# A change to a kernel

A Trainium2 kernel in raw Bass. Each change is traced through the code before it is run; then its result is given, and at the end why.

## The inputs

The reference program's inputs, by name, type and shape:

~~~text
dense_ctx: float32 [512, 16]
ids: int32 [512, 39]
tbl_0: float32 [125000, 16]
tbl_1: float32 [125000, 16]
tbl_2: float32 [125000, 16]
tbl_3: float32 [12500, 16]
tbl_4: float32 [12500, 16]
tbl_5: float32 [12500, 16]
tbl_6: float32 [125000, 16]
tbl_7: float32 [12500, 16]
tbl_8: float32 [125000, 16]
tbl_9: float32 [12500, 16]
tbl_10: float32 [1250, 16]
tbl_11: float32 [12500, 16]
tbl_12: float32 [125000, 16]
tbl_13: float32 [1000, 16]
tbl_14: float32 [12500, 16]
tbl_15: float32 [125000, 16]
tbl_16: float32 [12500, 16]
tbl_17: float32 [125000, 16]
tbl_18: float32 [125000, 16]
tbl_19: float32 [125000, 16]
tbl_20: float32 [125000, 16]
tbl_21: float32 [125000, 16]
tbl_22: float32 [125000, 16]
tbl_23: float32 [125000, 16]
tbl_24: float32 [1250, 16]
tbl_25: float32 [1000, 16]
tbl_26: float32 [1250, 16]
tbl_27: float32 [1000, 16]
tbl_28: float32 [1000, 16]
tbl_29: float32 [12500, 16]
tbl_30: float32 [12500, 16]
tbl_31: float32 [1000, 16]
tbl_32: float32 [1000, 16]
tbl_33: float32 [1000, 16]
tbl_34: float32 [1250, 16]
tbl_35: float32 [1000, 16]
tbl_36: float32 [1000, 16]
tbl_37: float32 [1000, 16]
tbl_38: float32 [12500, 16]
W_top1: float32 [400, 512]
b_top1: float32 [512]
W_top2: float32 [512, 256]
b_top2: float32 [256]
W_top3: float32 [256, 1]
L0_rec_W0: float32 [128, 1521]
L0_rec_b0: float32 [128]
L0_rec_W1: float32 [128, 4992]
L0_rec_b1: float32 [128]
L0_rec_W2: float32 [128, 4992]
L0_rec_b2: float32 [128]
~~~

## The kernel

This version passes the check below.

~~~python
from contextlib import ExitStack
import concourse.bass as bass
from concourse import mybir
B, F, D, H = 512, 39, 16, 128
P = 128
COLS = 512
TILES_PER_GROUP = COLS // P
GROUPS = B * D // COLS
TILES = GROUPS * TILES_PER_GROUP
GB = COLS // D
TB = P // D
GROUP_ROWS = GB * F
GATHERS = -(-GROUP_ROWS // P)
ROW_PARTS = -(-GROUP_ROWS // GATHERS)
SLOT_ROWS = ROW_PARTS * GATHERS
J1 = F + 1
COPIES = P // F
PAIRS = COPIES * F
BLOCKS = -(-(F // 2 + 1) // COPIES)
REP_ROWS = PAIRS + BLOCKS - 1
UNITS = COLS // H
CHUNKS = -(-F // UNITS)
WIDTH = [min(UNITS, F - UNITS * c) for c in range(CHUNKS)]
T_BANKS = 5
ACT_CHUNKS = [0, 1, 3, 5, 7, 9]
DVE_CHUNKS = [c for c in range(CHUNKS) if c not in ACT_CHUNKS]
NA, ND = len(ACT_CHUNKS), len(DVE_CHUNKS)
SLOTS = F - ND * UNITS + 1
SLOT = {c: UNITS * i for i, c in enumerate(ACT_CHUNKS)}
PARTNER = dict(zip(DVE_CHUNKS, ACT_CHUNKS))
B1_SLOT = SLOTS - 1
HALF = SLOTS // 2
LEFT = (HALF, 6, 3, 2)
BEHIND = 2
SECOND_SLOTS = 3
SLOT_USES = (BLOCKS - 1) // SECOND_SLOTS
RED = 4
X0_LOADS = COPIES + 1
W2_LOADS = [(0, SLOTS), (SLOTS, F)]
SPLIT_J = 30
W2_PIECES = [(0, 6), (6, 12), (12, SLOTS), (SLOTS, SPLIT_J)]
SPLIT_G_SLOTS = 3
SMALL_LOADS = 7 + TILES_PER_GROUP
WARM_UP = (5, 3, 0, 2)
WT1_LOADS = 3
PIECES = [(0, 3), (3, 4)]
TOP1, TOP2 = 512, 256
M1, M2 = TOP1 // P, TOP2 // P
FORM_AT = [6 + 4 * b for b in range(BLOCKS)]
PAIR_AT = [p + 5 for p in FORM_AT]
X0T_AT = 8
AHEAD = 2
GATHERS_EARLY = 3
GATHERS_AT = (3, 1, 3, 0)
G_AT = 2
G_COPY_AT = 5
BIAS_AT = 5
X1_LO_AT = 36
X1_LO_LAST_AT = 2
Z0_AT = 4
SUM_AT = (1, 3, 5, 7)
def tower_program(nc, ids, starts, table, dense_t, pair_a, pair_b, w1, w2, b0, b1, b2,
                  top1, top_b1, top2, top_b2, top3, identity, sample_mask, out):
    f32, f32r, i32 = mybir.dt.float32, mybir.dt.float32r, mybir.dt.int32
    ALU = mybir.AluOpType
    ACT = mybir.ActivationFunctionType
    AX = mybir.AxisListType
    ctx = ExitStack()
    with ctx:
        def sb(name, shape, dt=f32):
            return ctx.enter_context(nc.sbuf_tensor(name, shape, dt))
        def pb(name, shape):
            return ctx.enter_context(nc.psum_tensor(name, shape, f32))
        def sem(name):
            return ctx.enter_context(nc.semaphore(name))
        ids_all = sb("ids_all", [ROW_PARTS, GROUPS * GATHERS], i32)
        table_at = sb("table_at", [ROW_PARTS, GATHERS], i32)
        idx = sb("idx", [ROW_PARTS, GATHERS], i32)
        emb = sb("emb", [ROW_PARTS, GATHERS * D])
        emb_dram = nc.dram_tensor("emb_scratch", (GROUPS * ROW_PARTS, GATHERS * D), f32, kind="Internal").ap()
        rep = sb("rep", [REP_ROWS, COLS])
        shared = sb("shared", [P, 4, COLS])
        first = shared[0:PAIRS, SECOND_SLOTS, :]
        second = shared[0:PAIRS, 0:SECOND_SLOTS, :]
        x0t = sb("x0t", [P, TILES_PER_GROUP, J1])
        diag = sb("diag", [P, TILES_PER_GROUP, J1, TB])
        pairs = sb("pairs", [PAIRS, 2, COLS])
        x1 = sb("x1", [P, COLS])
        x1_hi = sb("x1_hi", [P, COLS], f32r)
        x1_lo = sb("x1_lo", [P, COLS], f32r)
        prod = sb("prod", [P, TILES_PER_GROUP, SLOTS, H])
        x2 = sb("x2", [P, 2, H])
        G = sb("G", [P, J1, B])
        w1_hi = sb("w1_hi", [P, F * H], f32r)
        w1_lo = sb("w1_lo", [P, F * H], f32r)
        w_pair = sb("w_pair", [PAIRS, BLOCKS * H])
        ident = sb("ident", [F, F])
        mask = sb("mask", [P, TB])
        z0 = sb("z0", [P, B])
        bias = sb("bias", [P, 2 + M1 + M2])
        bias16 = sb("bias16", [P, 1])
        wt1 = shared
        dense = sb("dense", [D, B])
        w3 = sb("w3", [P, M2])
        flat_g = G[:, :, :].rearrange("p j b -> p (j b)")
        w1_raw = flat_g[:, 0:F * H]
        at = F * H
        pair_a_raw = flat_g[0:PAIRS, at:at + BLOCKS * H]
        at += BLOCKS * H
        pair_b_raw = flat_g[0:PAIRS, at:at + BLOCKS * H]
        at = SPLIT_J * H
        w2_hi, w2_lo = w1_hi[:, 0:at], w1_lo[:, 0:at]
        g_hi = [w1_hi[:, at:at + B], w1_hi[:, at + B:at + 2 * B], x1_hi[:, :]]
        g_lo = [w1_lo[:, at:at + B], w1_lo[:, at + B:at + 2 * B], x1_lo[:, :]]
        flat_p = prod[:, :, :, :].rearrange("p a j h -> p (a j h)")
        w2_raw = flat_p[:, 0:F * H]
        at = F * H
        wt2 = flat_p[:, at:at + M1 * TOP2].rearrange("p (c n) -> p c n", c=M1)
        at += M1 * TOP2
        h1 = flat_p[:, at:at + M1 * B].rearrange("p (c n) -> p c n", c=M1)
        at += M1 * B
        h2 = flat_p[:, at:at + M2 * B].rearrange("p (c n) -> p c n", c=M2)
        at += M2 * B
        z2 = flat_p[:, at:at + B]
        y = flat_p[0:1, at + B:at + 2 * B]
        t_bank = [pb(f"t_bank{i}", [P, COLS]) for i in range(T_BANKS)]
        x0t_bank = pb("x0t_bank", [P, COLS])
        x1_bank = pb("x1_bank", [P, COLS])
        small_bank = pb("small_bank", [P, COLS])
        h1_bank = [x1_bank, x0t_bank, t_bank[2], t_bank[3]]
        h2_bank = [t_bank[1], t_bank[4]]
        g_psum = small_bank[:, 0:TB * J1].rearrange("p (j b) -> p j b", b=TB)
        x0t_psum = x0t_bank[:, 0:TILES_PER_GROUP * F].rearrange("p (s f) -> p s f", f=F)
        ids_loaded = sem("ids_loaded")
        w_loaded = sem("w_loaded")
        small_loaded = sem("small_loaded")
        ones_set = sem("ones_set")
        bias16_ready = sem("bias16_ready")
        index_ready = sem("index_ready")
        gathered = sem("gathered")
        emb_stored = sem("emb_stored")
        w_split_hi = sem("w_split_hi")
        w_split_lo = sem("w_split_lo")
        w_pair_ready = sem("w_pair_ready")
        x0_loaded = sem("x0_loaded")
        first_ready = sem("first_ready")
        second_ready = [sem(f"second_ready{i}") for i in range(SECOND_SLOTS)]
        x0t_mm = sem("x0t_mm")
        x0t_ready = sem("x0t_ready")
        pair_ready = sem("pair_ready")
        pair_mm = sem("pair_mm")
        x1_ready = sem("x1_ready")
        x1_hi_ready = sem("x1_hi_ready")
        x1_lo_ready = sem("x1_lo_ready")
        z0_ready = sem("z0_ready")
        t_mm = sem("t_mm")
        act_scaled = sem("act_scaled")
        dve_scaled = sem("dve_scaled")
        summed = sem("summed")
        folded = [sem(f"folded{i}") for i in range(TILES_PER_GROUP)]
        last_folded = sem("last_folded")
        diag_ready = sem("diag_ready")
        g_mm = sem("g_mm")
        g_copied = sem("g_copied")
        w2_loaded = [sem(f"w2_loaded{i}") for i in range(len(W2_LOADS))]
        w2_hi_ready = sem("w2_hi_ready")
        w2_lo_ready = sem("w2_lo_ready")
        g_hi_ready = sem("g_hi_ready")
        g_lo_ready = sem("g_lo_ready")
        z2_mm = sem("z2_mm")
        z2_ready = sem("z2_ready")
        wt1_loaded = sem("wt1_loaded")
        wt2_loaded = sem("wt2_loaded")
        top_mm = sem("top_mm")
        h_ready = sem("h_ready")
        y_ready = sem("y_ready")
        y_stored = sem("y_stored")
        block = ctx.enter_context(nc.Block())
        def scaled_before(t, c):
            tile, chunk = (t, c - T_BANKS) if c >= T_BANKS else (t - 1, c - T_BANKS + CHUNKS)
            if chunk in ACT_CHUNKS:
                return act_scaled, tile * NA + (ACT_CHUNKS.index(chunk) + 1)
            return dve_scaled, tile * ND + (DVE_CHUNKS.index(chunk) + 1)
        @block.sync
        def _(sp):
            sp.dma_start(ids_all[:, :], ids).then_inc(ids_loaded, 16)
            sp.dma_start(table_at[:, :], starts).then_inc(ids_loaded, 16)
            sp.dma_start(pair_a_raw, pair_a).then_inc(w_loaded, 16)
            sp.dma_start(pair_b_raw, pair_b).then_inc(w_loaded, 16)
            sp.dma_start(w1_raw, w1).then_inc(w_loaded, 16)
            for slot in range(TILES_PER_GROUP):
                sp.dma_start(prod[:, slot, B1_SLOT, :], b1.to_broadcast([P, H])).then_inc(small_loaded, 16)
            sp.dma_start(mask[:, :], sample_mask).then_inc(small_loaded, 16)
            sp.dma_start(ident[:, :], identity).then_inc(small_loaded, 16)
            sp.dma_start(bias[:, 0:1], b0).then_inc(small_loaded, 16)
            sp.dma_start(bias[:, 1:2], b2).then_inc(small_loaded, 16)
            sp.dma_start(bias[:, 2:2 + M1], top_b1).then_inc(small_loaded, 16)
            sp.dma_start(bias[:, 2 + M1:], top_b2).then_inc(small_loaded, 16)
            sp.dma_start(w3[:, :], top3).then_inc(small_loaded, 16)
            emb_rows = emb_dram.rearrange("p (i d) -> (p i) d", d=D)
            def store_rows(g):
                sp.wait_ge(gathered, (g + 1) * (16 * GATHERS))
                sp.dma_start(emb_dram[bass.ds(g * ROW_PARTS, ROW_PARTS), :], emb[:, :]).then_inc(emb_stored, 16)
            def load_x0(g, at_once):
                sp.wait_ge(emb_stored, (g + 1) * 16)
                src = emb_rows[bass.ds(g * SLOT_ROWS, GROUP_ROWS), :].rearrange("(b f) d -> f b d", f=F)
                for row in range(0, REP_ROWS, F):
                    n = min(F, REP_ROWS - row)
                    if row == 0 or at_once:
                        sp.dma_start(rep[row:row + n, :].rearrange("f (b d) -> f b d", d=D), src[0:n]).then_inc(x0_loaded, 16)
                    else:
                        if row == F:
                            sp.wait_ge(x0_loaded, g * (16 * X0_LOADS) + 16)
                        sp.dma_start(rep[row:row + n, :], rep[0:n, :]).then_inc(x0_loaded, 16)
            def factors(g):
                sp.wait_ge(x0_loaded, (g + 1) * (16 * X0_LOADS))
                for i in range(COPIES):
                    row = -i * BLOCKS % F
                    sp.dma_start(shared[i * F:(i + 1) * F, SECOND_SLOTS, :], rep[row:row + F, :]).then_inc(first_ready, 16)
                for b in range(1, BLOCKS):
                    if b > SECOND_SLOTS:
                        sp.wait_ge(pair_ready, g * BLOCKS + (b + 1 - SECOND_SLOTS))
                    k = (b - 1) % SECOND_SLOTS
                    sp.dma_start(second[:, k, :], rep[b:b + PAIRS, :]).then_inc(second_ready[k], 16)
            store_rows(0)
            load_x0(0, at_once=True)
            factors(0)
            def next_group(g, at_once):
                sp.wait_ge(pair_ready, g * BLOCKS)
                sp.wait_ge(x0t_mm, g)
                store_rows(g)
                load_x0(g, at_once)
                factors(g)
            next_group(1, at_once=True)
            with sp.Fori(2, GROUPS) as g:
                next_group(g, at_once=False)
            sp.wait_ge(pair_ready, GROUPS * BLOCKS)
            sp.dma_start(wt1[:, 0:3, :], top1[0:3 * P, :].rearrange("(c p) n -> p c n", p=P)).then_inc(wt1_loaded, 16)
            sp.dma_start(wt1[0:D, 3, :], top1[3 * P:, :]).then_inc(wt1_loaded, 16)
            sp.dma_start(dense[:, :], dense_t).then_inc(wt1_loaded, 16)
            for i, (a, b) in enumerate(W2_LOADS):
                sp.wait_ge(summed, (TILES - TILES_PER_GROUP + i + 1) * RED)
                sp.dma_start(w2_raw[:, a * H:b * H], w2[:, a * H:b * H]).then_inc(w2_loaded[i], 16)
            sp.wait_ge(summed, TILES * RED)
            sp.dma_start(wt2, top2.rearrange("(c p) n -> p c n", p=P)).then_inc(wt2_loaded, 16)
            sp.wait_ge(y_ready, 1)
            sp.dma_start(out.rearrange("b o -> o b"), y).then_inc(y_stored, 16)
            sp.wait_ge(y_stored, 16)
        @block.gpsimd
        def _(pool):
            pool.memset(x0t[:, :, :], 1.0).then_inc(ones_set, 1)
            pool.wait_ge(ids_loaded, 16 * 2)
            def index(g, first=False):
                if not first:
                    pool.wait_ge(gathered, g * (16 * GATHERS))
                pool.tensor_tensor(idx[:, :], ids_all[:, bass.ds(g * GATHERS, GATHERS)], table_at[:, :],
                                   ALU.add).then_inc(index_ready, 1)
                pool.wait_ge(index_ready, g + 1)
                if not first:
                    pool.wait_ge(emb_stored, g * 16)
            def gather(i):
                pool.indirect_dma_start(
                    out=emb[:, i * D:(i + 1) * D], out_offset=None, in_=table,
                    in_offset=bass.IndirectOffsetOnAxis(ap=idx[:, i:i + 1], axis=0),
                ).then_inc(gathered, 16)
            def diagonal(t, slot, first):
                pool.wait_ge(x0t_ready, t + 1)
                if not first:
                    pool.wait_ge(g_mm, t - TILES_PER_GROUP + 1)
                pool.tensor_tensor(
                    diag[:, slot, :, :],
                    x0t[:, slot, :].unsqueeze(2).to_broadcast([P, J1, TB]),
                    mask[:, :].unsqueeze(1).to_broadcast([P, J1, TB]), ALU.mult).then_inc(diag_ready, 1)
            def scaled(t):
                pool.wait_ge(act_scaled, (t + 1) * NA)
                pool.wait_ge(dve_scaled, (t + 1) * ND)
            def fold(slot):
                pool.dma_start(prod[:, slot, 0:HALF, :].rearrange("p j h -> p (j h)"),
                               prod[:, slot, HALF:, :].rearrange("p j h -> p (j h)"),
                               accum_op=ALU.add).then_inc(folded[slot], 16)
            for g in range(AHEAD):
                index(g, first=g == 0)
                for i in range(GATHERS):
                    gather(i)
            pool.wait_ge(small_loaded, 16 * SMALL_LOADS)
            index(AHEAD)
            for i in range(GATHERS_EARLY):
                gather(i)
            def group(g, first=False, gathers=True, early=True):
                for s in range(TILES_PER_GROUP):
                    t = g * TILES_PER_GROUP + s
                    if early and s == TILES_PER_GROUP - 1:
                        index(g + AHEAD + 1)
                    fold_before = not (first and s == 0)
                    if fold_before:
                        scaled(t - 1)
                    diagonal(t, s, first)
                    if fold_before:
                        fold((s - 1) % TILES_PER_GROUP)
                    if gathers:
                        begin = GATHERS_EARLY + sum(GATHERS_AT[:s])
                        for i in range(begin, begin + GATHERS_AT[s]):
                            gather(i)
                    if early and s == TILES_PER_GROUP - 1:
                        for i in range(GATHERS_EARLY):
                            gather(i)
            group(0, first=True)
            with pool.Fori(1, GROUPS - AHEAD - 1) as g:
                group(g)
            group(GROUPS - AHEAD - 1, early=False)
            group(GROUPS - AHEAD, gathers=False, early=False)
            group(GROUPS - 1, gathers=False, early=False)
        @block.tensor
        def _(pe):
            def pair_product(g, b):
                pe.wait_ge(pair_ready, g * BLOCKS + (b + 1))
                if b == 0 and not (isinstance(g, int) and g == 0):
                    pe.wait_ge(x1_ready, g)
                pe.matmul(x1_bank[:, :], w_pair[:, b * H:(b + 1) * H], pairs[:, b % 2, :],
                          start=b == 0, stop=b == BLOCKS - 1).then_inc(pair_mm, 1)
            def transpose_x0(g, first):
                if first:
                    pe.wait_ge(x0_loaded, 16 * X0_LOADS)
                for s in range(TILES_PER_GROUP):
                    mm = pe.transpose(x0t_psum[:, s, :], rep[0:F, s * P:(s + 1) * P], ident[:, :])
                mm.then_inc(x0t_mm, 1)
            def g_product(t, slot):
                pe.wait_ge(summed, (t + 1) * RED)
                pe.wait_ge(diag_ready, t + 1)
                if not (isinstance(t, int) and t == 0):
                    pe.wait_ge(g_copied, t)
                pe.matmul(small_bank[:, 0:TB * J1], x2[:, slot % 2, :],
                          diag[:, slot, :, :].rearrange("p j b -> p (j b)"),
                          start=True, stop=True).then_inc(g_mm, 1)
            def t_chunk(t, s, c, first_tile, then_x0t):
                if then_x0t is not None:
                    pe.wait_ge(x0_loaded, (then_x0t + 1) * (16 * X0_LOADS))
                    pe.wait_ge(x0t_ready, then_x0t * TILES_PER_GROUP)
                if not (first_tile and c < T_BANKS):
                    pe.wait_ge(*scaled_before(t, c))
                cols = slice(c * COLS, c * COLS + WIDTH[c] * H)
                acc = t_bank[c % T_BANKS][:, 0:WIDTH[c] * H]
                hi, lo = x1_hi[:, s * P:(s + 1) * P], x1_lo[:, s * P:(s + 1) * P]
                pe.matmul(acc, hi, w1_hi[:, cols], start=True, stop=False)
                pe.matmul(acc, hi, w1_lo[:, cols], start=False, stop=False)
                pe.matmul(acc, lo, w1_hi[:, cols], start=False, stop=True).then_inc(t_mm, 1)
            def group(g, first=False, last=False):
                for s in range(TILES_PER_GROUP):
                    t = g * TILES_PER_GROUP + s
                    pe.wait_ge(x1_lo_ready, g * len(PIECES) + (1 if s < 3 else 2))
                    for c in range(CHUNKS):
                        p = s * CHUNKS + c
                        t_chunk(t, s, c, first and s == 0, g + 1 if p == X0T_AT and not last else None)
                        if c == G_AT and not (first and s <= BEHIND):
                            g_product(t - BEHIND - 1, (s - BEHIND - 1) % TILES_PER_GROUP)
                        if not last:
                            if p == X0T_AT:
                                transpose_x0(g + 1, False)
                            if p in PAIR_AT:
                                pair_product(g + 1, PAIR_AT.index(p))
            def warm_up(n):
                for _ in range(n):
                    pe.matmul(t_bank[T_BANKS - 1][:, :], w_pair[:, 0:P], w_pair[:, 0:COLS], start=True, stop=True)
            pe.wait_ge(w_pair_ready, 1)
            warm_up(WARM_UP[0])
            pe.wait_ge(small_loaded, 16 * SMALL_LOADS)
            transpose_x0(0, True)
            warm_up(WARM_UP[1])
            for b in range(BLOCKS):
                pair_product(0, b)
                warm_up(WARM_UP[2])
            warm_up(WARM_UP[3])
            pe.wait_ge(w_split_lo, 1)
            group(0, first=True)
            with pe.Fori(1, GROUPS - 1) as g:
                group(g)
            group(GROUPS - 1, last=True)
            g_product(TILES - 3, 1)
            def first_layer(m, rows, weights, features, start=False, stop=False):
                return pe.matmul(h1_bank[m][:, :], wt1[0:rows, weights, m * P:(m + 1) * P], features,
                                 start=start, stop=stop)
            pe.wait_ge(wt1_loaded, 16 * WT1_LOADS)
            pe.wait_ge(z0_ready, GROUPS)
            for m in range(M1):
                if m == 2:
                    pe.wait_ge(act_scaled, TILES * NA)
                    pe.wait_ge(dve_scaled, TILES * ND)
                if m == M1 - 1:
                    g_product(TILES - 2, 2)
                first_layer(m, P, 0, z0[:, :], start=True)
                first_layer(m, D, 3, dense[:, :])
            g_product(TILES - 1, 3)
            z2_bank = t_bank[0][:, :]
            pe.wait_ge(g_copied, TILES)
            for loaded in w2_loaded:
                pe.wait_ge(loaded, 16)
            for j in range(SPLIT_J, F):
                pe.matmul(z2_bank, w2_raw[:, j * H:(j + 1) * H], G[:, j, :], start=j == SPLIT_J, stop=False)
            for m in range(M1):
                first_layer(m, P, 1, G[:, F, :])
            for j in range(SPLIT_J):
                for i, (begin, end) in enumerate(W2_PIECES):
                    if j == begin:
                        pe.wait_ge(w2_lo_ready, i + 1)
                pe.wait_ge(g_hi_ready, j + 1)
                hi, lo, slot = w2_hi[:, j * H:(j + 1) * H], w2_lo[:, j * H:(j + 1) * H], j % SPLIT_G_SLOTS
                pe.matmul(z2_bank, hi, g_hi[slot], start=False, stop=False)
                pe.matmul(z2_bank, lo, g_hi[slot], start=False, stop=False)
                pe.wait_ge(g_lo_ready, j + 1)
                pe.matmul(z2_bank, hi, g_lo[slot], start=False, stop=j == SPLIT_J - 1).then_inc(z2_mm, 1)
            pe.wait_ge(z2_ready, 1)
            for m in range(M1):
                first_layer(m, P, 2, z2, stop=True).then_inc(top_mm, 1)
            pe.wait_ge(wt2_loaded, 16)
            for m in range(M2):
                for c in range(M1):
                    pe.wait_ge(h_ready, c + 1)
                    mm = pe.matmul(h2_bank[m][:, :], wt2[:, c, m * P:(m + 1) * P], h1[:, c, :],
                                   start=c == 0, stop=c == M1 - 1)
                mm.then_inc(top_mm, 1)
            for m in range(M2):
                pe.wait_ge(h_ready, M1 + m + 1)
                mm = pe.matmul(small_bank[0:1, :], w3[:, m:m + 1], h2[:, m, :], start=m == 0, stop=m == M2 - 1)
            mm.then_inc(top_mm, 1)
        @block.scalar
        def _(act):
            def copy_x0t(g, s, first):
                t = g * TILES_PER_GROUP + s
                act.wait_ge(x0t_mm, g + 1)
                if not first:
                    prev = t - TILES_PER_GROUP
                    act.wait_ge(act_scaled, (prev + 1) * NA)
                    act.wait_ge(dve_scaled, (prev + 1) * ND)
                    act.wait_ge(diag_ready, prev + 1)
                act.activation(x0t[:, s, 0:F], x0t_psum[:, s, :], ACT.Copy).then_inc(x0t_ready, 1)
            def bias_x1(g, first):
                act.wait_ge(pair_mm, (g + 1) * BLOCKS)
                if not first:
                    act.wait_ge(x1_lo_ready, g * len(PIECES))
                    act.wait_ge(z0_ready, g)
                act.activation(x1[:, :], x1_bank[:, :], ACT.Identity, bias=bias[:, 0:1]).then_inc(x1_ready, 1)
            def split_x1_hi(g, i, first):
                a, b = PIECES[i]
                act.wait_ge(x1_ready, g + 1)
                if not first:
                    act.wait_ge(t_mm, (g - 1) * (TILES_PER_GROUP * CHUNKS) + b * CHUNKS)
                act.activation(x1_hi[:, a * P:b * P], x1[:, a * P:b * P], ACT.Copy).then_inc(x1_hi_ready, 1)
            def copy_g(t, g, s):
                act.wait_ge(g_mm, t + 1)
                act.activation(G[:, :, bass.ds(g * GB + s * TB, TB)], g_psum, ACT.Copy).then_inc(g_copied, 1)
            def scale_chunk(t, s, c, first):
                act.wait_ge(t_mm, t * CHUNKS + (c + 1))
                if c == ACT_CHUNKS[0]:
                    act.wait_ge(x0t_ready, t + 1)
                    if not first:
                        act.wait_ge(summed, (t - TILES_PER_GROUP + 1) * RED)
                for u in range(WIDTH[c]):
                    j = c * UNITS + u
                    last = act.activation(prod[:, s, SLOT[c] + u, :], t_bank[c % T_BANKS][:, u * H:(u + 1) * H],
                                          ACT.Copy, scale=x0t[:, s, j:j + 1])
                last.then_inc(act_scaled, 1)
            def group(g, first=False, last=False):
                for s in range(TILES_PER_GROUP):
                    t = g * TILES_PER_GROUP + s
                    for c in ACT_CHUNKS:
                        scale_chunk(t, s, c, first)
                        if s == 0 and c == ACT_CHUNKS[1]:
                            split_x1_hi(g, 1, first)
                        if c == 0:
                            if s > 0 and not last:
                                copy_x0t(g + 1, s - 1, False)
                            if s == 0 and not first:
                                copy_x0t(g, TILES_PER_GROUP - 1, False)
                        if c == G_COPY_AT and not (first and s <= BEHIND):
                            copy_g(t - BEHIND - 1, g if s > BEHIND else g - 1, (s - BEHIND - 1) % TILES_PER_GROUP)
                        if not last:
                            if s == 3 and c == BIAS_AT:
                                bias_x1(g + 1, False)
                                split_x1_hi(g + 1, 0, False)
            act.wait_ge(w_loaded, 16 * 3)
            act.activation(w1_hi[:, :], w1_raw, ACT.Copy).then_inc(w_split_hi, 1)
            act.wait_ge(ones_set, 1)
            act.wait_ge(small_loaded, 16 * SMALL_LOADS)
            for s in range(TILES_PER_GROUP):
                copy_x0t(0, s, True)
            bias_x1(0, True)
            split_x1_hi(0, 0, True)
            group(0, first=True)
            with act.Fori(1, GROUPS - 1) as g:
                group(g)
            group(GROUPS - 1, last=True)
            copy_g(TILES - 3, GROUPS - 1, 1)
            def split_w2_hi(i):
                begin, end = W2_PIECES[i]
                for k, (a, b) in enumerate(W2_LOADS):
                    if a <= begin < b:
                        act.wait_ge(w2_loaded[k], 16)
                cols = slice(begin * H, end * H)
                act.activation(w2_hi[:, cols], w2_raw[:, cols], ACT.Copy).then_inc(w2_hi_ready, 1)
            act.wait_ge(t_mm, TILES * CHUNKS)
            for i in range(3):
                split_w2_hi(i)
            copy_g(TILES - 2, GROUPS - 1, 2)
            split_w2_hi(3)
            copy_g(TILES - 1, GROUPS - 1, 3)
            act.wait_ge(g_copied, TILES)
            for j in range(SPLIT_J):
                if j >= SPLIT_G_SLOTS:
                    act.wait_ge(z2_mm, j - SPLIT_G_SLOTS + 1)
                act.activation(g_hi[j % SPLIT_G_SLOTS], G[:, j, :], ACT.Copy).then_inc(g_hi_ready, 1)
            act.wait_ge(bias16_ready, 1)
            act.wait_ge(z2_mm, SPLIT_J)
            act.activation(z2, t_bank[0][:, :], ACT.Identity, bias=bias16[:, 0:1]).then_inc(z2_ready, 1)
            for m in range(M1):
                act.wait_ge(top_mm, m + 1)
                act.activation(h1[:, m, :], h1_bank[m][:, :], ACT.Relu, bias=bias[:, 2 + m:3 + m]).then_inc(h_ready, 1)
            for m in range(M2):
                act.wait_ge(top_mm, M1 + m + 1)
                act.activation(h2[:, m, :], h2_bank[m][:, :], ACT.Relu,
                               bias=bias[:, 2 + M1 + m:3 + M1 + m]).then_inc(h_ready, 1)
            act.wait_ge(top_mm, M1 + M2 + 1)
            act.activation(y, small_bank[0:1, :], ACT.Copy).then_inc(y_ready, 1)
        @block.vector
        def _(dve):
            def form_pairs(g, b, at_start):
                if b == 0:
                    dve.wait_ge(first_ready, (g + 1) * (16 * COPIES))
                else:
                    k = (b - 1) % SECOND_SLOTS
                    dve.wait_ge(second_ready[k], g * (16 * SLOT_USES) + 16 * ((b - 1) // SECOND_SLOTS + 1))
                if not (at_start and b < 2):
                    dve.wait_ge(pair_mm, g * BLOCKS + max(b - 1, 0))
                dve.tensor_tensor(pairs[:, b % 2, :], first, rep[0:PAIRS, :] if b == 0 else second[:, k, :],
                                  ALU.mult).then_inc(pair_ready, 1)
            def split_x1_lo(g, i):
                a, b = PIECES[i]
                dve.wait_ge(x1_hi_ready, g * len(PIECES) + (i + 1))
                dve.tensor_tensor(x1_lo[:, a * P:b * P], x1[:, a * P:b * P], x1_hi[:, a * P:b * P],
                                  ALU.subtract).then_inc(x1_lo_ready, 1)
            def scale_chunk(t, s, c):
                partner = PARTNER[c]
                dve.wait_ge(t_mm, t * CHUNKS + (c + 1))
                dve.wait_ge(act_scaled, t * NA + (ACT_CHUNKS.index(partner) + 1))
                for u in range(UNITS):
                    j = c * UNITS + u
                    unit = prod[:, s, SLOT[partner] + u, :]
                    last = dve.scalar_tensor_tensor(unit, t_bank[c % T_BANKS][:, u * H:(u + 1) * H],
                                                    x0t[:, s, j:j + 1], unit, ALU.mult, ALU.add)
                last.then_inc(dve_scaled, 1)
            def sum_z0(g):
                dve.wait_ge(x1_ready, g + 1)
                dve.tensor_reduce(z0[:, bass.ds(g * GB, GB)], x1[:, :].rearrange("p (b d) -> p b d", d=D),
                                  AX.X, ALU.add).then_inc(z0_ready, 1)
            def fold_last(t, slot):
                dve.wait_ge(act_scaled, (t + 1) * NA)
                dve.wait_ge(dve_scaled, (t + 1) * ND)
                dve.tensor_tensor(prod[:, slot, 0:HALF, :], prod[:, slot, 0:HALF, :], prod[:, slot, HALF:, :],
                                  ALU.add).then_inc(last_folded, 1)
            def sum_over_j(t, g, slot, i, by_dve=False):
                if i > 0:
                    dve.wait_ge(summed, t * RED + i)
                elif by_dve:
                    dve.wait_ge(last_folded, 1)
                else:
                    dve.wait_ge(folded[slot], (g + 1) * 16)
                n = LEFT[i] // 2
                left, right = prod[:, slot, 0:n, :], prod[:, slot, LEFT[i] - n:LEFT[i], :]
                out = left
                if i == RED - 1:
                    if not (isinstance(t, int) and t < 2):
                        dve.wait_ge(g_mm, t - 1)
                    out = x2[:, slot % 2, :].unsqueeze(1)
                dve.tensor_tensor(out, left, right, ALU.add).then_inc(summed, 1)
            def group(g, first=False, last=False):
                for s in range(TILES_PER_GROUP):
                    t = g * TILES_PER_GROUP + s
                    for c in range(CHUNKS):
                        p = s * CHUNKS + c
                        if c in DVE_CHUNKS:
                            scale_chunk(t, s, c)
                        if not last:
                            if p in FORM_AT:
                                form_pairs(g + 1, FORM_AT.index(p), False)
                            if p == X1_LO_AT:
                                split_x1_lo(g + 1, 0)
                        if p == X1_LO_LAST_AT:
                            split_x1_lo(g, 1)
                        if p == Z0_AT:
                            sum_z0(g)
                        if c in SUM_AT and not (first and s < BEHIND):
                            sum_over_j(t - BEHIND, g if s >= BEHIND else g - 1, (s - BEHIND) % TILES_PER_GROUP,
                                       SUM_AT.index(c))
            dve.wait_ge(w_loaded, 16 * 3)
            dve.tensor_tensor(w_pair[:, :], pair_a_raw, pair_b_raw, ALU.add).then_inc(w_pair_ready, 1)
            dve.wait_ge(w_split_hi, 1)
            dve.tensor_tensor(w1_lo[:, :], w1_raw, w1_hi[:, :], ALU.subtract).then_inc(w_split_lo, 1)
            dve.wait_ge(small_loaded, 16 * SMALL_LOADS)
            dve.tensor_scalar(bias16[:, :], bias[:, 1:2], float(D), None, ALU.mult).then_inc(bias16_ready, 1)
            for b in range(BLOCKS):
                form_pairs(0, b, True)
            split_x1_lo(0, 0)
            group(0, first=True)
            with dve.Fori(1, GROUPS - 1) as g:
                group(g)
            group(GROUPS - 1, last=True)
            for i in range(RED):
                sum_over_j(TILES - 2, GROUPS - 1, 2, i)
            fold_last(TILES - 1, 3)
            for i in range(RED):
                sum_over_j(TILES - 1, GROUPS - 1, 3, i, by_dve=True)
            def split_w2_lo(i):
                begin, end = W2_PIECES[i]
                cols = slice(begin * H, end * H)
                dve.wait_ge(w2_hi_ready, i + 1)
                dve.tensor_tensor(w2_lo[:, cols], w2_raw[:, cols], w2_hi[:, cols],
                                  ALU.subtract).then_inc(w2_lo_ready, 1)
            for i in range(3):
                split_w2_lo(i)
            for j in range(SPLIT_J):
                if j == 3:
                    split_w2_lo(3)
                slot = j % SPLIT_G_SLOTS
                dve.wait_ge(g_hi_ready, j + 1)
                dve.tensor_tensor(g_lo[slot], G[:, j, :], g_hi[slot], ALU.subtract).then_inc(g_lo_ready, 1)
def kernel(**inputs):
    import numpy as np
    import concourse.bacc as _bacc
    from concourse.bass_utils import run_bass_kernel_spmd as _run
    w0 = np.asarray(inputs["L0_rec_W0"]).reshape(H, F, F)
    def in_blocks(w, keep):
        wide = np.concatenate([w, w], axis=0)
        wide = np.ascontiguousarray(np.concatenate([wide, wide], axis=1))
        out = np.zeros((BLOCKS, COPIES, F, H), w.dtype)
        for b in range(BLOCKS):
            for i in range(COPIES):
                if keep(b + i * BLOCKS):
                    out[b, i] = wide[-i * BLOCKS % F:, b:].diagonal()[:, 0:F].T
        return out.reshape(BLOCKS, PAIRS, H).transpose(1, 0, 2).reshape(PAIRS, BLOCKS * H)
    def by_k(w):
        return np.ascontiguousarray(np.asarray(w).reshape(H, F, H).transpose(2, 1, 0)).reshape(H, F * H)
    sample_mask = np.repeat(np.eye(TB, dtype=np.float32), D, axis=0)
    tables = [np.asarray(inputs[f"tbl_{f}"]) for f in range(F)]
    start = np.cumsum([0] + [t.shape[0] for t in tables[:-1]])
    starts = np.zeros(SLOT_ROWS, np.int32)
    starts[:GROUP_ROWS] = np.tile(start, GB)
    ids = np.asarray(inputs["ids"]).reshape(GROUPS, GROUP_ROWS)
    padding = np.zeros((GROUPS, SLOT_ROWS - GROUP_ROWS), ids.dtype)
    ids = np.concatenate([ids, padding], axis=1).reshape(GROUPS, ROW_PARTS, GATHERS).transpose(1, 0, 2)
    arrays = {
        "ids": np.ascontiguousarray(ids).reshape(ROW_PARTS, GROUPS * GATHERS),
        "starts": starts.reshape(ROW_PARTS, GATHERS),
        "table": np.concatenate(tables),
        "dense_t": np.ascontiguousarray(np.asarray(inputs["dense_ctx"]).T),
        "pair_a": in_blocks(w0.transpose(1, 2, 0), lambda shift: 2 * shift < F),
        "pair_b": in_blocks(w0.transpose(2, 1, 0), lambda shift: 0 < 2 * shift < F),
        "w1": by_k(inputs["L0_rec_W1"]),
        "w2": by_k(inputs["L0_rec_W2"]),
        "b0": np.asarray(inputs["L0_rec_b0"]).reshape(H, 1),
        "b1": np.asarray(inputs["L0_rec_b1"]).reshape(1, H),
        "b2": np.asarray(inputs["L0_rec_b2"]).reshape(H, 1),
        "top1": np.ascontiguousarray(inputs["W_top1"]),
        "top_b1": np.ascontiguousarray(np.asarray(inputs["b_top1"]).reshape(M1, P).T),
        "top2": np.ascontiguousarray(inputs["W_top2"]),
        "top_b2": np.ascontiguousarray(np.asarray(inputs["b_top2"]).reshape(M2, P).T),
        "top3": np.ascontiguousarray(np.asarray(inputs["W_top3"]).reshape(M2, P).T),
        "identity": np.eye(F, dtype=np.float32),
        "sample_mask": sample_mask,
    }
    nc = _bacc.Bacc("TRN2", target_bir_lowering=False, num_devices=1)
    aps = {n: nc.dram_tensor(f"in_{n}", a.shape, mybir.dt.from_np(a.dtype), kind="ExternalInput").ap()
           for n, a in arrays.items()}
    out = nc.dram_tensor("out_y", (B, 1), mybir.dt.float32, kind="ExternalOutput").ap()
    tower_program(nc, out=out, **aps)
    r = _run(nc, [{f"in_{n}": a for n, a in arrays.items()}], core_ids=[0])
    return r.results[0]["out_y"]
~~~

## The check

Each version is built for the chip and then run in the instruction-level simulator with its race detector on. The run must end, and the outputs must be finite and agree with the reference within bounds. A version can fail by a data race, a semaphore race, a deadlock, NaN or inf, wrong values, a read of memory that it has not written, or a refusal by the build. The simulator fills memory that was never written with NaN and refuses most reads of bytes that still belong to an earlier tile. The race detector takes semaphore waits and drains, with what follows from them, as order. Queue order serves between TensorE's matmuls and transposes, except in the row-tile case below; on another engine it does not order a compute instruction's write after an earlier compute instruction's read, whatever the distance. It also counts as data races, when nothing orders them, two engines on one PSUM bank and 32-partition quadrant, reads included; two matmuls from different row tiles of one tiling mode into one bank and quadrant; and two Pool instructions in which different Q7 cores both read or both write the same 16 partitions, the cores being counted from each operand's start partition. A wait on an engine's compute instruction covers its earlier compute instructions. Most reads of SBUF or PSUM bytes last written under another tensor's name are refused, padding included.

## Change 1, to the kernel above

~~~diff
--- before.py
+++ after.py
@@ -50,8 +50,8 @@
 PAIR_AT = [p + 5 for p in FORM_AT]
 X0T_AT = 8
 AHEAD = 2
-GATHERS_EARLY = 3
-GATHERS_AT = (3, 1, 3, 0)
+GATHERS_EARLY = 9
+INDEX_TILE = 1
 G_AT = 2
 G_COPY_AT = 5
 BIAS_AT = 5
@@ -75,10 +75,10 @@
             return ctx.enter_context(nc.semaphore(name))
         ids_all = sb("ids_all", [ROW_PARTS, GROUPS * GATHERS], i32)
         table_at = sb("table_at", [ROW_PARTS, GATHERS], i32)
-        idx = sb("idx", [ROW_PARTS, GATHERS], i32)
-        emb = sb("emb", [ROW_PARTS, GATHERS * D])
+        idx = sb("idx", [ROW_PARTS, 2, GATHERS], i32)
+        emb = sb("emb", [ROW_PARTS, 2, GATHERS * D])
         emb_dram = nc.dram_tensor("emb_scratch", (GROUPS * ROW_PARTS, GATHERS * D), f32, kind="Internal").ap()
-        rep = sb("rep", [REP_ROWS, COLS])
+        rep = sb("rep", [REP_ROWS, 2, COLS])
         shared = sb("shared", [P, 4, COLS])
         first = shared[0:PAIRS, SECOND_SLOTS, :]
         second = shared[0:PAIRS, 0:SECOND_SLOTS, :]
@@ -137,7 +137,7 @@
         ones_set = sem("ones_set")
         bias16_ready = sem("bias16_ready")
         index_ready = sem("index_ready")
-        gathered = sem("gathered")
+        gathered = [sem(f"gathered{half}") for half in range(2)]
         emb_stored = sem("emb_stored")
         w_split_hi = sem("w_split_hi")
         w_split_lo = sem("w_split_lo")
@@ -198,42 +198,45 @@
             sp.dma_start(bias[:, 2 + M1:], top_b2).then_inc(small_loaded, 16)
             sp.dma_start(w3[:, :], top3).then_inc(small_loaded, 16)
             emb_rows = emb_dram.rearrange("p (i d) -> (p i) d", d=D)
-            def store_rows(g):
-                sp.wait_ge(gathered, (g + 1) * (16 * GATHERS))
-                sp.dma_start(emb_dram[bass.ds(g * ROW_PARTS, ROW_PARTS), :], emb[:, :]).then_inc(emb_stored, 16)
-            def load_x0(g, at_once):
+            def store_rows(g, half):
+                sp.wait_ge(gathered[half], (g + 2 - half) * (8 * GATHERS))
+                sp.dma_start(emb_dram[bass.ds(g * ROW_PARTS, ROW_PARTS), :], emb[:, half, :]).then_inc(emb_stored, 16)
+            def load_x0(g, half, at_once):
                 sp.wait_ge(emb_stored, (g + 1) * 16)
                 src = emb_rows[bass.ds(g * SLOT_ROWS, GROUP_ROWS), :].rearrange("(b f) d -> f b d", f=F)
                 for row in range(0, REP_ROWS, F):
                     n = min(F, REP_ROWS - row)
                     if row == 0 or at_once:
-                        sp.dma_start(rep[row:row + n, :].rearrange("f (b d) -> f b d", d=D), src[0:n]).then_inc(x0_loaded, 16)
+                        sp.dma_start(rep[row:row + n, half, :].rearrange("f (b d) -> f b d", d=D), src[0:n]).then_inc(x0_loaded, 16)
                     else:
                         if row == F:
-                            sp.wait_ge(x0_loaded, g * (16 * X0_LOADS) + 16)
-                        sp.dma_start(rep[row:row + n, :], rep[0:n, :]).then_inc(x0_loaded, 16)
-            def factors(g):
-                sp.wait_ge(x0_loaded, (g + 1) * (16 * X0_LOADS))
+                            sp.wait_ge(x0_loaded, (g + 1) * (16 * X0_LOADS) - 16 * (X0_LOADS - 1))
+                        sp.dma_start(rep[row:row + n, half, :], rep[0:n, half, :]).then_inc(x0_loaded, 16)
+            def factors(g, half):
+                if not (isinstance(g, int) and g == 0):
+                    sp.wait_ge(pair_ready, g * BLOCKS)
+                sp.wait_ge(x0_loaded, g * (16 * X0_LOADS) + 16 * X0_LOADS)
                 for i in range(COPIES):
                     row = -i * BLOCKS % F
-                    sp.dma_start(shared[i * F:(i + 1) * F, SECOND_SLOTS, :], rep[row:row + F, :]).then_inc(first_ready, 16)
+                    sp.dma_start(shared[i * F:(i + 1) * F, SECOND_SLOTS, :], rep[row:row + F, half, :]).then_inc(first_ready, 16)
                 for b in range(1, BLOCKS):
                     if b > SECOND_SLOTS:
                         sp.wait_ge(pair_ready, g * BLOCKS + (b + 1 - SECOND_SLOTS))
                     k = (b - 1) % SECOND_SLOTS
-                    sp.dma_start(second[:, k, :], rep[b:b + PAIRS, :]).then_inc(second_ready[k], 16)
-            store_rows(0)
-            load_x0(0, at_once=True)
-            factors(0)
-            def next_group(g, at_once):
-                sp.wait_ge(pair_ready, g * BLOCKS)
-                sp.wait_ge(x0t_mm, g)
-                store_rows(g)
-                load_x0(g, at_once)
-                factors(g)
-            next_group(1, at_once=True)
-            with sp.Fori(2, GROUPS) as g:
-                next_group(g, at_once=False)
+                    sp.dma_start(second[:, k, :], rep[b:b + PAIRS, half, :]).then_inc(second_ready[k], 16)
+            def x0_of(g, half, at_once):
+                if not (isinstance(g, int) and g < 2):
+                    sp.wait_ge(x0t_mm, g - 1)
+                store_rows(g, half)
+                load_x0(g, half, at_once)
+            x0_of(0, 0, at_once=True)
+            factors(0, 0)
+            x0_of(1, 1, at_once=True)
+            with sp.Fori(1, GROUPS - 2, 2) as odd:
+                for g, half in ((odd, 1), (odd + 1, 0)):
+                    factors(g, half)
+                    x0_of(g + 1, 1 - half, at_once=False)
+            factors(GROUPS - 1, 1)
             sp.wait_ge(pair_ready, GROUPS * BLOCKS)
             sp.dma_start(wt1[:, 0:3, :], top1[0:3 * P, :].rearrange("(c p) n -> p c n", p=P)).then_inc(wt1_loaded, 16)
             sp.dma_start(wt1[0:D, 3, :], top1[3 * P:, :]).then_inc(wt1_loaded, 16)
@@ -250,19 +253,19 @@
         def _(pool):
             pool.memset(x0t[:, :, :], 1.0).then_inc(ones_set, 1)
             pool.wait_ge(ids_loaded, 16 * 2)
-            def index(g, first=False):
-                if not first:
-                    pool.wait_ge(gathered, g * (16 * GATHERS))
-                pool.tensor_tensor(idx[:, :], ids_all[:, bass.ds(g * GATHERS, GATHERS)], table_at[:, :],
+            def index(g, half):
+                if not (isinstance(g, int) and g < 2):
+                    pool.wait_ge(gathered[half], (g - half) * (8 * GATHERS))
+                pool.tensor_tensor(idx[:, half, :], ids_all[:, bass.ds(g * GATHERS, GATHERS)], table_at[:, :],
                                    ALU.add).then_inc(index_ready, 1)
                 pool.wait_ge(index_ready, g + 1)
-                if not first:
-                    pool.wait_ge(emb_stored, g * 16)
-            def gather(i):
+                if not (isinstance(g, int) and g < 2):
+                    pool.wait_ge(emb_stored, (g - 1) * 16)
+            def gather(i, half):
                 pool.indirect_dma_start(
-                    out=emb[:, i * D:(i + 1) * D], out_offset=None, in_=table,
-                    in_offset=bass.IndirectOffsetOnAxis(ap=idx[:, i:i + 1], axis=0),
-                ).then_inc(gathered, 16)
+                    out=emb[:, half, i * D:(i + 1) * D], out_offset=None, in_=table,
+                    in_offset=bass.IndirectOffsetOnAxis(ap=idx[:, half, i:i + 1], axis=0),
+                ).then_inc(gathered[half], 16)
             def diagonal(t, slot, first):
                 pool.wait_ge(x0t_ready, t + 1)
                 if not first:
@@ -279,37 +282,37 @@
                                prod[:, slot, HALF:, :].rearrange("p j h -> p (j h)"),
                                accum_op=ALU.add).then_inc(folded[slot], 16)
             for g in range(AHEAD):
-                index(g, first=g == 0)
+                index(g, g)
                 for i in range(GATHERS):
-                    gather(i)
+                    gather(i, g)
             pool.wait_ge(small_loaded, 16 * SMALL_LOADS)
-            index(AHEAD)
+            index(AHEAD, 0)
             for i in range(GATHERS_EARLY):
-                gather(i)
-            def group(g, first=False, gathers=True, early=True):
+                gather(i, 0)
+            def group(g, half, first=False, gathers=True, early=True):
                 for s in range(TILES_PER_GROUP):
                     t = g * TILES_PER_GROUP + s
-                    if early and s == TILES_PER_GROUP - 1:
-                        index(g + AHEAD + 1)
+                    if early and s == INDEX_TILE:
+                        index(g + AHEAD + 1, 1 - half)
                     fold_before = not (first and s == 0)
                     if fold_before:
                         scaled(t - 1)
                     diagonal(t, s, first)
                     if fold_before:
                         fold((s - 1) % TILES_PER_GROUP)
-                    if gathers:
-                        begin = GATHERS_EARLY + sum(GATHERS_AT[:s])
-                        for i in range(begin, begin + GATHERS_AT[s]):
-                            gather(i)
-                    if early and s == TILES_PER_GROUP - 1:
-                        for i in range(GATHERS_EARLY):
-                            gather(i)
-            group(0, first=True)
-            with pool.Fori(1, GROUPS - AHEAD - 1) as g:
-                group(g)
-            group(GROUPS - AHEAD - 1, early=False)
-            group(GROUPS - AHEAD, gathers=False, early=False)
-            group(GROUPS - 1, gathers=False, early=False)
+                    if gathers and s < INDEX_TILE:
+                        for i in range(GATHERS_EARLY, GATHERS):
+                            gather(i, half)
+                    if early and s >= INDEX_TILE:
+                        for i in range(3 * (s - INDEX_TILE), 3 * (s - INDEX_TILE) + 3):
+                            gather(i, 1 - half)
+            group(0, 0, first=True)
+            with pool.Fori(1, GROUPS - AHEAD - 2, 2) as odd:
+                for g, half in ((odd, 1), (odd + 1, 0)):
+                    group(g, half)
+            group(GROUPS - AHEAD - 1, 1, early=False)
+            group(GROUPS - AHEAD, 0, gathers=False, early=False)
+            group(GROUPS - 1, 1, gathers=False, early=False)
         @block.tensor
         def _(pe):
             def pair_product(g, b):
@@ -318,11 +321,11 @@
                     pe.wait_ge(x1_ready, g)
                 pe.matmul(x1_bank[:, :], w_pair[:, b * H:(b + 1) * H], pairs[:, b % 2, :],
                           start=b == 0, stop=b == BLOCKS - 1).then_inc(pair_mm, 1)
-            def transpose_x0(g, first):
+            def transpose_x0(half, first):
                 if first:
                     pe.wait_ge(x0_loaded, 16 * X0_LOADS)
                 for s in range(TILES_PER_GROUP):
-                    mm = pe.transpose(x0t_psum[:, s, :], rep[0:F, s * P:(s + 1) * P], ident[:, :])
+                    mm = pe.transpose(x0t_psum[:, s, :], rep[0:F, half, s * P:(s + 1) * P], ident[:, :])
                 mm.then_inc(x0t_mm, 1)
             def g_product(t, slot):
                 pe.wait_ge(summed, (t + 1) * RED)
@@ -344,7 +347,7 @@
                 pe.matmul(acc, hi, w1_hi[:, cols], start=True, stop=False)
                 pe.matmul(acc, hi, w1_lo[:, cols], start=False, stop=False)
                 pe.matmul(acc, lo, w1_hi[:, cols], start=False, stop=True).then_inc(t_mm, 1)
-            def group(g, first=False, last=False):
+            def group(g, half, first=False, last=False):
                 for s in range(TILES_PER_GROUP):
                     t = g * TILES_PER_GROUP + s
                     pe.wait_ge(x1_lo_ready, g * len(PIECES) + (1 if s < 3 else 2))
@@ -355,7 +358,7 @@
                             g_product(t - BEHIND - 1, (s - BEHIND - 1) % TILES_PER_GROUP)
                         if not last:
                             if p == X0T_AT:
-                                transpose_x0(g + 1, False)
+                                transpose_x0(1 - half, False)
                             if p in PAIR_AT:
                                 pair_product(g + 1, PAIR_AT.index(p))
             def warm_up(n):
@@ -371,10 +374,11 @@
                 warm_up(WARM_UP[2])
             warm_up(WARM_UP[3])
             pe.wait_ge(w_split_lo, 1)
-            group(0, first=True)
-            with pe.Fori(1, GROUPS - 1) as g:
-                group(g)
-            group(GROUPS - 1, last=True)
+            group(0, 0, first=True)
+            with pe.Fori(1, GROUPS - 2, 2) as odd:
+                for g, half in ((odd, 1), (odd + 1, 0)):
+                    group(g, half)
+            group(GROUPS - 1, 1, last=True)
             g_product(TILES - 3, 1)
             def first_layer(m, rows, weights, features, start=False, stop=False):
                 return pe.matmul(h1_bank[m][:, :], wt1[0:rows, weights, m * P:(m + 1) * P], features,
@@ -522,7 +526,7 @@
             act.activation(y, small_bank[0:1, :], ACT.Copy).then_inc(y_ready, 1)
         @block.vector
         def _(dve):
-            def form_pairs(g, b, at_start):
+            def form_pairs(g, half, b, at_start):
                 if b == 0:
                     dve.wait_ge(first_ready, (g + 1) * (16 * COPIES))
                 else:
@@ -530,7 +534,7 @@
                     dve.wait_ge(second_ready[k], g * (16 * SLOT_USES) + 16 * ((b - 1) // SECOND_SLOTS + 1))
                 if not (at_start and b < 2):
                     dve.wait_ge(pair_mm, g * BLOCKS + max(b - 1, 0))
-                dve.tensor_tensor(pairs[:, b % 2, :], first, rep[0:PAIRS, :] if b == 0 else second[:, k, :],
+                dve.tensor_tensor(pairs[:, b % 2, :], first, rep[0:PAIRS, half, :] if b == 0 else second[:, k, :],
                                   ALU.mult).then_inc(pair_ready, 1)
             def split_x1_lo(g, i):
                 a, b = PIECES[i]
@@ -571,7 +575,7 @@
                         dve.wait_ge(g_mm, t - 1)
                     out = x2[:, slot % 2, :].unsqueeze(1)
                 dve.tensor_tensor(out, left, right, ALU.add).then_inc(summed, 1)
-            def group(g, first=False, last=False):
+            def group(g, half, first=False, last=False):
                 for s in range(TILES_PER_GROUP):
                     t = g * TILES_PER_GROUP + s
                     for c in range(CHUNKS):
@@ -580,7 +584,7 @@
                             scale_chunk(t, s, c)
                         if not last:
                             if p in FORM_AT:
-                                form_pairs(g + 1, FORM_AT.index(p), False)
+                                form_pairs(g + 1, 1 - half, FORM_AT.index(p), False)
                             if p == X1_LO_AT:
                                 split_x1_lo(g + 1, 0)
                         if p == X1_LO_LAST_AT:
@@ -597,12 +601,13 @@
             dve.wait_ge(small_loaded, 16 * SMALL_LOADS)
             dve.tensor_scalar(bias16[:, :], bias[:, 1:2], float(D), None, ALU.mult).then_inc(bias16_ready, 1)
             for b in range(BLOCKS):
-                form_pairs(0, b, True)
+                form_pairs(0, 0, b, True)
             split_x1_lo(0, 0)
-            group(0, first=True)
-            with dve.Fori(1, GROUPS - 1) as g:
-                group(g)
-            group(GROUPS - 1, last=True)
+            group(0, 0, first=True)
+            with dve.Fori(1, GROUPS - 2, 2) as odd:
+                for g, half in ((odd, 1), (odd + 1, 0)):
+                    group(g, half)
+            group(GROUPS - 1, 1, last=True)
             for i in range(RED):
                 sum_over_j(TILES - 2, GROUPS - 1, 2, i)
             fold_last(TILES - 1, 3)
~~~

### Trace

1. Hunks in order.
 - Constants: `GATHERS_EARLY` 3 to 9, `GATHERS_AT` removed, `INDEX_TILE = 1` added.
 - `idx`, `emb` and `rep` gain a middle dimension of 2.
 - `gathered` becomes two semaphores, one per half.
 - sync: `store_rows`, `load_x0` and `factors` take `half`; `next_group` becomes `x0_of`; the loop goes in pairs.
 - gpsimd: `index`, `gather` and `group` take `half`, with a new gather schedule and a paired loop.
 - tensor: `transpose_x0` reads one half of `rep`; paired loop.
 - vector: `form_pairs` reads one half of `rep`; paired loop. scalar is untouched.

2. Constants: GROUPS 16, TILES 64, GATHERS 10, ROW_PARTS 125, BLOCKS 7, X0_LOADS 4 (rows 0, 39, 78, 117 of 123), COPIES 3.

3. SBUF bytes per partition. ids_all 640, table_at 40, idx 80, emb 1280, rep 4096, shared 8192, x0t 640, diag 5120, pairs 4096, x1 with hi and lo 6144, prod 49152, x2 1024, G 81920, w1_hi and w1_lo 39936, w_pair 3584, ident 156, mask 32, z0 2048, bias 32, bias16 4, dense 2048, w3 8. The sum is 210272; rounding each tensor up to 32 bytes adds 96, giving 210368. The Trainium skill's SBUF page gives 224 KiB less 16 KiB of descriptor scratch, about 208 KiB. It fits by about 2,400 bytes.

4. Loop coverage. Sync: `Fori(1, GROUPS - 2, 2)` gives odd = 1, 3, ..., 13. Each trip runs factors(odd,1), x0_of(odd+1,0), factors(odd+1,0), x0_of(odd+2,1). The last trip ends with x0_of(15,1), and `factors(GROUPS - 1, 1)` follows. Tensor and vector run groups 1 to 14 in the loop, then 15. Pool's loop has odd = 1, ..., 11, so groups 1 to 12, then 13, 14, 15. Half is g mod 2 everywhere. The largest dynamic indices are emb_dram row 15·125+125 = 2000 and ids_all column 160, both exact ends.

5. Gather schedule. Startup gathers groups 0 and 1 fully and 0 to 8 of group 2. Group 0, s=0, issues gather 9 of group 2 with `half` 0. At s=1 comes `index(3, 1)`, then gathers 0-2, 3-5 and 6-8 at s=1, 2, 3 into half 1. Group 1, s=0, issues gather 9 of group 3 into half 1. Group 12 (half 0) indexes group 15 in half 1, and group 13 issues its gather 9. Each group gets ten, each column once.

6. Gathered counts. `sp.wait_ge(gathered[half], (g + 2 - half) * (8 * GATHERS))`: g=0 waits 160, g=1 waits 160, g=2 waits 320, g=15 waits 16·80 = 1280, the whole of half 1. Can an increment of a later group meet that wait? Gathers of g+2 follow `index(g+2)`, which waits `emb_stored` at (g+1)·16, so store g has finished; store g came after this wait. No foreign increment can stand in.

7. Reuse of `idx[half]` and `emb[half]`. `index(g)` waits gathered[half] at (g-half)·80: g=2 gives 160, g=3 gives 160, g=4 gives 320, each all gathers through g-2, so old indices are no longer read. For g=0 and 1 the buffers are new. After the add it waits `index_ready` g+1, which orders the gathers behind the index write, as indices are made in ascending g. `emb_stored` at (g-1)·16 means stores 0 to g-2 landed. Could store g-1 have supplied part of that count? Sync waits `emb_stored` in `load_x0` before it goes on to the next store, so stores are serial. The Trainium skill's DMA page warns of two in-flight DMAs sharing a semaphore; two stores are never in flight together.

8. Reuse of `rep[half]`. x0_of(2,0) overwrites what group 0 put there. Readers of it: the three `first` DMAs, the six `second` DMAs, `form_pairs(0, 0, 0, ...)` and the PE transpose. `factors(1,1)` precedes it and waits `pair_ready` 7; each pair product waited its first or second DMA, so those DMAs and the direct read are finished. Is the transpose covered? `sp.wait_ge(x0t_mm, g - 1)` with g=2 waits 1, the transpose of group 0. For general g: pair_ready (g-1)·7 covers group g-2, and x0t_mm g-1 covers its transpose. For g=15 these are 98 and 14. Closed.

9. Reads of new `rep` data. `factors(g)` waits x0_loaded (g+1)·64 before any DMA from `rep`. `form_pairs` at b=0 reads `rep[0:PAIRS, half, :]` after first_ready (g+1)·48, whose DMAs were issued behind that x0_loaded wait. PE waits `(then_x0t + 1) * (16 * X0_LOADS)` for group g+1 and reads half 1-half. Loads of g+2 start only after factors(g+1) waited the same count, so the threshold cannot be met by a later group. In `load_x0` the row==F wait is (g+1)·64-48 = g·64+16: only the first load is in flight then, since the previous 64 per group were waited.

10. Does running x0 ahead endanger `shared`? The removed `next_group` had the pair_ready wait before the stores; it now stands at the head of `factors`, at g·7, before the `first` slot and the three second slots are refilled. b=4, 5, 6 still wait g·7+2, +3, +4, so slot reuse is held. The final wt1 load over `shared` waits pair_ready 112.

11. Deadlock? Pool in group g, s=1, blocks on emb_stored (g+2)·16, store g+1. Sync issues it after factors(g), which needs pair_ready g·7+4, formed by vector in group g-1 at p=18. That point needs folds only of tiles earlier than the ones Pool has yet to issue. It also needs x0t_mm g, the transpose made by PE in group g-2 (or at startup), and gather 9 of g+1, issued by Pool in group g-1, s=0. For g=0: store 1 needs factors(0) and startup gathers. For g=1: store 2 needs gather 9 of group 2 from group 0, s=0, and pair_ready 11 from vector group 0. Nothing waits on what Pool issues after its block.

12. Next link: vector group g at p=6 needs first_ready of g+1, hence x0_of(g+1), already reached by step 11, and pair_ready (g+1)·7, formed in group g-1 by p=30. PE at p=8 needs the same load. At startup factors(0) needs only vector and PE, and neither waits Pool before group 0. Progress holds at the end too: factors(15) needs pair_ready 105, formed in group 13.

13. Operand legality. `rep[0:F, half, ...]` keeps partitions in dim 0 with a contiguous run. `idx[:, half, i:i + 1]` is one element per partition. All Pool adds start at partition 0, so Q7 cores keep their own partitions. All bytes of `rep`, 123 rows per half, are loaded before use; `first` reaches row 70 at most.

14. Weighing. No fault was met. The riskiest access is the early load into `rep[:, half, :]`, closed by `sp.wait_ge(x0t_mm, g - 1)` and the pair_ready wait at the head of the preceding `factors`. The SBUF margin is the remaining small risk. The forecast is that the version passes.

Verdict before the run: it passes the check (chance of passing: 88 in 100).

### Result

The version passed the check. It also gave the right result on a Trainium2 chip.

## Why change 1 passed

A near version failed with a semaphore race:

~~~text
SemaphoreRace: SP (I-69) waits for semaphore $106 gathered >= 160, which can be met by Pool (I-253) (incremented it to 16), Pool (I-256) (incremented it to 32), Pool (I-259) (incremented it to 48), Pool (I-262) (incremented it to 64), Pool (I-265) (incremented it to 80), Pool (I-268) (incremented it to 96), Pool (I-271) (incremented it to 112), Pool (I-274) (incremented it to 128), Pool (I-277) (incremented it to 144), Pool (I-280) (incremented it to 160) and also by Pool (I-285) (incremented it to 176), Pool (I-288) (incremented it to 192), Pool (I-291) (incremented it to 208), Pool (I-294) (incremented it to 224), Pool (I-297) (incremented it to 240), Pool (I-300) (incremented it to 256),  [cut]
~~~

From that version to this one:

~~~diff
--- before.py
+++ after.py
@@ -138,5 +138,5 @@
         bias16_ready = sem("bias16_ready")
         index_ready = sem("index_ready")
-        gathered = sem("gathered")
+        gathered = [sem(f"gathered{half}") for half in range(2)]
         emb_stored = sem("emb_stored")
         w_split_hi = sem("w_split_hi")
@@ -200,5 +200,5 @@
             emb_rows = emb_dram.rearrange("p (i d) -> (p i) d", d=D)
             def store_rows(g, half):
-                sp.wait_ge(gathered, (g + 1) * (16 * GATHERS))
+                sp.wait_ge(gathered[half], (g + 2 - half) * (8 * GATHERS))
                 sp.dma_start(emb_dram[bass.ds(g * ROW_PARTS, ROW_PARTS), :], emb[:, half, :]).then_inc(emb_stored, 16)
             def load_x0(g, half, at_once):
@@ -256,5 +256,5 @@
             def index(g, half):
                 if not (isinstance(g, int) and g < 2):
-                    pool.wait_ge(gathered, (g - 1) * (16 * GATHERS))
+                    pool.wait_ge(gathered[half], (g - half) * (8 * GATHERS))
                 pool.tensor_tensor(idx[:, half, :], ids_all[:, bass.ds(g * GATHERS, GATHERS)], table_at[:, :],
                                    ALU.add).then_inc(index_ready, 1)
@@ -266,5 +266,5 @@
                     out=emb[:, half, i * D:(i + 1) * D], out_offset=None, in_=table,
                     in_offset=bass.IndirectOffsetOnAxis(ap=idx[:, half, i:i + 1], axis=0),
-                ).then_inc(gathered, 16)
+                ).then_inc(gathered[half], 16)
             def diagonal(t, slot, first):
                 pool.wait_ge(x0t_ready, t + 1)
~~~

The easiest place to break is the count that releases `store_rows`. With `emb` and `idx` in two halves, `index` skips its `gathered` and `emb_stored` waits for `g < 2`, so the gathers of groups 0 and 1 are in flight together.

In the near version both incremented one `gathered`. The message shows SP's wait for 160 being met by Pool I-253 to I-280, ten gathers reaching 160, and also by I-285 onward, which go past 160. Those later ones are likely group 1's gathers. The message supplies the rule: a wait is a race if it can also be met by an increment that is ordered neither after the wait nor after the increments it counts. The Trainium skill's DMA page gives the hardware ground: two DMAs in flight on one semaphore can fill a count before the first has landed.

Here `gathered[half]` gives each half its own count. For group 0, `(g + 2 - half) * (8 * GATHERS)` is 160, exactly the ten gathers of half 0. The next gathers into that half, group 2's, follow `pool.wait_ge(emb_stored, (g - 1) * 16)`, which is 16 for g = 2: store 0, which SP issues after its own wait. So no later gather can meet it.

The original single semaphore was safe because `index(1)` waited for `gathered` 160 and `emb_stored` 16 before group 1's gathers. A stale store on the chip in the near version is not run.

The trace in hindsight. Steps 6 and 7 decided it. Step 6 recounts correctly: 160, 160, 320 and 1280, with `emb_stored` at (g+1)·16 ahead of group g+2's gathers. Step 14 named `rep[:, half, :]` as riskiest, while the near run broke at `gathered`; step 6 had already closed that.

One step is false. Step 12 says "factors(0) needs only vector and PE": it also waits `x0_loaded` 64, whose loads follow store 0, and that store waits `gathered[half]` at 160, incremented by Pool's ten gathers. The conclusion survives, since Pool issues those before group 0.

The SBUF sum of 210368 recounts. The pass settles the step 3 margin for the build and the progress argument of steps 11 and 12.

To carry over. When a buffer filled by DMAs is doubled so that two groups are in flight, check for the wait on each half's completion count that the increments it does not count, the other half's and those of the next fill of that half, are on another semaphore or are ordered behind the wait or behind the increments that wait counts.
